# Early first-pass maxima extended to the whole first group, PE filler matmuls around the stage boundary, bias copies moved to ScalarE

A Trainium2 kernel in raw Bass, reviewed for correctness before it was run.

## The reference

~~~python
import numpy as np
import jax
import jax.numpy as jnp
def _softmax(x, axis=-1):
    return jax.nn.softmax(x, axis=axis)
def _gelu(x):
    return jax.nn.gelu(x, approximate=True)
def _silu(x):
    return jax.nn.silu(x)
def _sigmoid(x):
    return jax.nn.sigmoid(x)
def _layernorm(x, axis=-1, eps=1e-05):
    m = jnp.mean(x, axis=axis, keepdims=True)
    v = jnp.var(x, axis=axis, keepdims=True)
    return (x - m) / jnp.sqrt(v + eps)
def _scatter_add(tgt, idx, src, axis=0):
    return tgt.at[idx].add(src)
def _segment_sum(src, seg, n):
    return jax.ops.segment_sum(src, seg, n)
kernel_name = 'mk_seq_postln_d1_jaxref_r4_68da40'
def setup_inputs(seed: int=0):
    np.random.seed(seed)
    _w = jnp.asarray
    def _L0_attn_setup():
        import jax, jax.numpy as jnp
        from jax import lax
        import numpy as np
        import math
        EMBED_DIM = 256
        NUM_HEADS = 16
        REDUCTION = 2
        key = jax.random.key(seed)
        ks = jax.random.split(key, 11)
        B, N, C = (2, 1024, EMBED_DIM)
        s = 1.0 / math.sqrt(C)
        return {'x': jax.random.normal(ks[0], (B, N, C), jnp.float32), 'q_w': jax.random.normal(ks[1], (C, C), jnp.float32) * s, 'q_b': jax.random.normal(ks[2], (C,), jnp.float32) * s, 'k_w': jax.random.normal(ks[3], (C, C), jnp.float32) * s, 'k_b': jax.random.normal(ks[4], (C,), jnp.float32) * s, 'v_w': jax.random.normal(ks[5], (C, C), jnp.float32) * s, 'v_b': jax.random.normal(ks[6], (C,), jnp.float32) * s, 'conv_w': jax.random.normal(ks[7], (C, 1, 3), jnp.float32) * 0.5, 'conv_b': jax.random.normal(ks[8], (C,), jnp.float32) * 0.1, 'out_w': jax.random.normal(ks[9], (C, C), jnp.float32) * s, 'out_b': jax.random.normal(ks[10], (C,), jnp.float32) * s}
    _L0_attn_in = _L0_attn_setup()
    def _L0_ffn_setup():
        import jax, jax.numpy as jnp
        import numpy as np
        B, S, H, F, G = (8, 512, 256, 1024, 128)
        EPS = 1e-05
        def _dequant(q, scales, g):
            K, N = q.shape
            w = (q.astype(jnp.float32) - 128.0).reshape(K // g, g, N) * scales[:, None, :]
            return w.reshape(K, N)
        key = jax.random.key(seed)
        ks = jax.random.split(key, 8)
        x = jax.random.normal(ks[0], (B, S, H), dtype=jnp.float32)
        ln_gamma = jnp.ones((H,), jnp.float32)
        ln_beta = jnp.zeros((H,), jnp.float32)
        fc1_q = jax.random.randint(ks[1], (H, F), 0, 64, dtype=jnp.int32)
        fc2_q = jax.random.randint(ks[2], (F, H), 0, 64, dtype=jnp.int32)
        fc1_scales = jax.random.uniform(ks[3], (H // G, F), jnp.float32) * 0.02 + 0.001
        fc2_scales = jax.random.uniform(ks[4], (F // G, H), jnp.float32) * 0.02 + 0.001
        fc1_bias = jax.random.normal(ks[5], (F,), jnp.float32) * 0.02
        fc2_bias = jax.random.normal(ks[6], (H,), jnp.float32) * 0.02
        return {'x': x, 'ln_gamma': ln_gamma, 'ln_beta': ln_beta, 'fc1_q': fc1_q, 'fc1_scales': fc1_scales, 'fc1_bias': fc1_bias, 'fc2_q': fc2_q, 'fc2_scales': fc2_scales, 'fc2_bias': fc2_bias}
    _L0_ffn_in = _L0_ffn_setup()
    _d = {'L0_attn_x': _L0_attn_in['x'], 'L0_attn_q_w': _L0_attn_in['q_w'], 'L0_attn_q_b': _L0_attn_in['q_b'], 'L0_attn_k_w': _L0_attn_in['k_w'], 'L0_attn_k_b': _L0_attn_in['k_b'], 'L0_attn_v_w': _L0_attn_in['v_w'], 'L0_attn_v_b': _L0_attn_in['v_b'], 'L0_attn_conv_w': _L0_attn_in['conv_w'], 'L0_attn_conv_b': _L0_attn_in['conv_b'], 'L0_attn_out_w': _L0_attn_in['out_w'], 'L0_attn_out_b': _L0_attn_in['out_b'], 'L0_ffn_ln_gamma': _L0_ffn_in['ln_gamma'], 'L0_ffn_ln_beta': _L0_ffn_in['ln_beta'], 'L0_ffn_fc1_q': _L0_ffn_in['fc1_q'], 'L0_ffn_fc1_scales': _L0_ffn_in['fc1_scales'], 'L0_ffn_fc1_bias': _L0_ffn_in['fc1_bias'], 'L0_ffn_fc2_q': _L0_ffn_in['fc2_q'], 'L0_ffn_fc2_scales': _L0_ffn_in['fc2_scales'], 'L0_ffn_fc2_bias': _L0_ffn_in['fc2_bias']}
    _x0 = _d['L0_attn_x']
    _d['L0_attn_x'] = jax.random.normal(jax.random.fold_in(jax.random.key(seed), 1), (8, 2048, 256), dtype=_x0.dtype)
    del _x0
    return _d
def reference(L0_attn_x, L0_attn_q_w, L0_attn_q_b, L0_attn_k_w, L0_attn_k_b, L0_attn_v_w, L0_attn_v_b, L0_attn_conv_w, L0_attn_conv_b, L0_attn_out_w, L0_attn_out_b, L0_ffn_ln_gamma, L0_ffn_ln_beta, L0_ffn_fc1_q, L0_ffn_fc1_scales, L0_ffn_fc1_bias, L0_ffn_fc2_q, L0_ffn_fc2_scales, L0_ffn_fc2_bias):
    def _L0_attn_ref(x, q_w, q_b, k_w, k_b, v_w, v_b, conv_w, conv_b, out_w, out_b):
        import jax, jax.numpy as jnp
        from jax import lax
        import numpy as np
        import math
        EMBED_DIM = 256
        NUM_HEADS = 16
        REDUCTION = 2
        B, N, C = x.shape
        H = NUM_HEADS
        D = C // H
        scale = 1.0 / math.sqrt(D)
        q = x @ q_w.T + q_b
        xd = jnp.transpose(x, (0, 2, 1))
        xd = lax.conv_general_dilated(xd, conv_w, window_strides=(REDUCTION,), padding=[(1, 1)], feature_group_count=C, dimension_numbers=('NCH', 'OIH', 'NCH'))
        xd = xd + conv_b[None, :, None]
        xd = jnp.transpose(xd, (0, 2, 1))
        k = xd @ k_w.T + k_b
        v = xd @ v_w.T + v_b
        Nk = k.shape[1]
        q = q.reshape(B, N, H, D).transpose(0, 2, 1, 3)
        k = k.reshape(B, Nk, H, D).transpose(0, 2, 1, 3)
        v = v.reshape(B, Nk, H, D).transpose(0, 2, 1, 3)
        att = jnp.einsum('bhnd,bhmd->bhnm', q, k) * scale
        att = jax.nn.softmax(att, axis=-1)
        out = jnp.einsum('bhnm,bhmd->bhnd', att, v)
        out = out.transpose(0, 2, 1, 3).reshape(B, N, C)
        return out @ out_w.T + out_b
    def _L0_ffn_ref(x, ln_gamma, ln_beta, fc1_q, fc1_scales, fc1_bias, fc2_q, fc2_scales, fc2_bias):
        import jax, jax.numpy as jnp
        import numpy as np
        B, S, H, F, G = (8, 512, 256, 1024, 128)
        EPS = 1e-05
        def _dequant(q, scales, g):
            K, N = q.shape
            w = (q.astype(jnp.float32) - 128.0).reshape(K // g, g, N) * scales[:, None, :]
            return w.reshape(K, N)
        residual = x
        mu = jnp.mean(x, axis=-1, keepdims=True)
        var = jnp.mean(jnp.square(x - mu), axis=-1, keepdims=True)
        h = (x - mu) * jax.lax.rsqrt(var + EPS) * ln_gamma + ln_beta
        hf = h.reshape(-1, H)
        w1 = _dequant(fc1_q, fc1_scales, G)
        y = hf @ w1 + fc1_bias
        y = jax.nn.silu(y)
        w2 = _dequant(fc2_q, fc2_scales, G)
        z = y @ w2 + fc2_bias
        return residual + 0.5 * z.reshape(residual.shape)
    x = L0_attn_x
    x = _layernorm(x + _L0_attn_ref(x, L0_attn_q_w, L0_attn_q_b, L0_attn_k_w, L0_attn_k_b, L0_attn_v_w, L0_attn_v_b, L0_attn_conv_w, L0_attn_conv_b, L0_attn_out_w, L0_attn_out_b), axis=-1)
    x = _layernorm(x + _L0_ffn_ref(x, L0_ffn_ln_gamma, L0_ffn_ln_beta, L0_ffn_fc1_q, L0_ffn_fc1_scales, L0_ffn_fc1_bias, L0_ffn_fc2_q, L0_ffn_fc2_scales, L0_ffn_fc2_bias), axis=-1)
    return x
_drawn_inputs = setup_inputs
def setup_inputs(seed=0):
    import zlib
    import numpy as np
    out = dict(_drawn_inputs(seed))
    spreads = {'L0_ffn_ln_gamma': (1.0, 0.2), 'L0_ffn_ln_beta': (0.0, 0.1)}
    factors = {'L0_attn_q_b': 26.569,
     'L0_attn_k_b': 200.0,
     'L0_attn_v_b': 3.293,
     'L0_attn_conv_b': 2.745,
     'L0_attn_out_b': 2.714,
     'L0_ffn_fc1_bias': 63.989,
     'L0_ffn_fc2_bias': 200.0}
    for name, (base, spread) in spreads.items():
        noise = np.random.default_rng([zlib.crc32(name.encode()), seed]).standard_normal(out[name].shape)
        drawn = base * np.exp(spread * noise) if base else spread * noise
        out[name] = jnp.asarray(drawn.astype(out[name].dtype))
    for name, factor in factors.items():
        out[name] = (out[name] * factor).astype(out[name].dtype)
    return out
~~~

## The kernel before

This version passed the check below.

Parts that the change does not touch are left out, as marked.

~~~python
from contextlib import ExitStack
import concourse.bass as bass
from concourse import mybir
F32 = mybir.dt.float32
F32R = mybir.dt.float32r
I32 = mybir.dt.int32
ALU = mybir.AluOpType
ACT = mybir.ActivationFunctionType
AX = mybir.AxisListType
P = 128
B, N, C = 8, 2048, 256
H, D = 16, 16
NK = N // 2
F = 1024
QB = 512
NB = B * N // QB
BPB = N // QB
CC = C // P
FC = F // P
TT = QB // P
KB = QB // 2
KT = NK // P
G = 4
HG = H // G
KROWS = 3 * D
HALF = P // 2
VC = 2 * D
DEN = NB * H // P
STEPS = G * KT
LEAD = 14
EARLY = 5
EPS = 1e-5
QB_C, KB_C, VB_C, CB_C, GA_C, BE_C, CW_C, B1_C = 0, 2, 4, 6, 8, 10, 12, 18
NCOLS = B1_C + FC
OB_R, B2_R, S1_R, S2_R = 0, C, 2 * C, 2 * C + CC * F
NROWS = S2_R + FC * C
def build_layer(nc, x, x_c, wq_t, wk_t, wv_t, wo_t, w1_q, w2_q, cols, rows, out):
    x_blk = x.rearrange("(n t p) c -> n p t c", t=TT, p=P)
    out_blk = out.rearrange("(n t p) c -> n p t c", t=TT, p=P)
    scratch = lambda name, shape: nc.dram_tensor(name, shape, F32, kind="Internal").ap()
    q_hi_d, q_lo_d = scratch("q_hi_d", [NB, C, QB]), scratch("q_lo_d", [NB, C, QB])
    k_hi_d, k_lo_d = scratch("k_hi_d", [B, C, NK]), scratch("k_lo_d", [B, C, NK])
    v_d = scratch("v_d", [B, P, G, KT * HG * D])
    x_cols = x_c.rearrange("b (c p) n -> b p c n", p=P)
    o_d = scratch("o_d", [NB, H, VC, QB])
    rden_d = scratch("rden_d", [NB, H, QB])
    all_dens = o_d.rearrange("n h c t -> (n h) c t")[:, D, :].rearrange("(k p) t -> k p t", p=P)
    all_rdens = rden_d.rearrange("n h t -> (n h) t").rearrange("(k p) t -> k p t", p=P)
    with ExitStack() as whole:
        keep = lambda name, shape, dt=F32: whole.enter_context(nc.sbuf_tensor(name, shape, dt))
        col = keep("col", [P, NCOLS])
        ident = keep("ident", [P, P])
# ... lines 53 to 55 left out
        b1 = keep("b1", [P, FC])
        ob = keep("ob", [P, TT, C])
        b2_half = keep("b2_half", [P, TT, C])
        qb_scaled = keep("qb_scaled", [P, CC])
        minus_half = keep("minus_half", [P, TT])
        with ExitStack() as until_finish:
            room = lambda name, shape, dt=F32: until_finish.enter_context(nc.sbuf_tensor(name, shape, dt, side="right"))
            q_s = [room(f"q_s{g}", [P, 2, QB], F32R) for g in range(G)]
            k_s = [room(f"k_s{g}", [P, 2, NK], F32R) for g in range(G)]
            v_s = [room(f"v_s{g}", [P, KT, HG, VC]) for g in range(G)]
            q_loaded = [until_finish.enter_context(nc.semaphore(f"q_loaded{g}")) for g in range(G)]
            kv_loaded = [until_finish.enter_context(nc.semaphore(f"kv_loaded{g}")) for g in range(G)]
            w_int, w_s = room("w_int", [P, CC, F], I32), room("w_s", [P, CC, F])
            w1_f = room("w1_f", [P, CC, F])
            first_ps = [until_finish.enter_context(nc.psum_tensor(f"first_ps{i}", [P, 2, NK // 2], F32)) for i in range(2)]
            half_max = [room(f"half_max{i}", [P, 2, 2 * TT, 2]) for i in range(2)]
            first_mm, first_used = (until_finish.enter_context(nc.semaphore(n)) for n in ("first_mm", "first_used"))
            w_loaded = until_finish.enter_context(nc.semaphore("w_loaded"))
            with ExitStack() as until_attention:
                wq, wk, wv = (until_attention.enter_context(nc.sbuf_tensor(n, [P, CC, C], F32, side="right")) for n in ("wq", "wk", "wv"))
                project(nc, locals())
            two = range(2)
            mark = lambda name: whole.enter_context(nc.semaphore(name))
# ... lines 79 to 92 left out
def stage(nc):
    ctx = ExitStack()
    sb = lambda name, shape, dt=F32: ctx.enter_context(nc.sbuf_tensor(name, shape, dt))
    ps = lambda name, shape: ctx.enter_context(nc.psum_tensor(name, shape, F32))
    sem = lambda name: ctx.enter_context(nc.semaphore(name))
    return ctx, sb, ps, sem
def load_q(sp, e, n, g):
    for h in range(2):
        for r, src in enumerate((e["q_hi_d"], e["q_hi_d"], e["q_lo_d"])):
            heads = src[n][g * HG * D:(g + 1) * HG * D, :].rearrange("(a h d) t -> h d a t", h=2, d=D)
            at = h * HALF + r * D
            sp.dma_start(e["q_s"][g][at:at + D, :, :].bitcast(F32), heads[h]).then_inc(e["q_loaded"][g], 16)
def load_kv(sp, e, b, g):
    for h in range(2):
        for r, src in enumerate((e["k_hi_d"], e["k_lo_d"], e["k_hi_d"])):
            heads = src[b][g * HG * D:(g + 1) * HG * D, :].rearrange("(a h d) t -> h d a t", h=2, d=D)
            at = h * HALF + r * D
            sp.dma_start(e["k_s"][g][at:at + D, :, :].bitcast(F32), heads[h]).then_inc(e["kv_loaded"][g], 16)
    vs = e["v_d"][b][:, g, :].rearrange("p (a d) -> p a d", d=D)
    sp.dma_start(e["v_s"][g][:, :, :, :].rearrange("p t h c -> p (t h) c")[:, :, 0:D], vs).then_inc(e["kv_loaded"][g], 16)
# ... lines 113 to 122 left out
def load_w1(pool, e):
    pool.dma_start(e["w_int"][:, :, :], e["w1_q"].rearrange("(a p) n -> p a n", p=P)).then_inc(e["w_loaded"], 16)
    for c in range(CC):
        scales = e["rows"][:, S1_R + c * F:S1_R + (c + 1) * F]
        pool.dma_start(e["w_s"][:, c, :], scales.to_broadcast([P, F])).then_inc(e["w_loaded"], 16)
def load_w2(pool, e):
    pool.dma_start(e["w_int"][:, :, :].rearrange("p c n -> p (c n)").rearrange("p (a n) -> p a n", n=C),
                 e["w2_q"].rearrange("(a p) n -> p a n", p=P)).then_inc(e["w_loaded"], 16)
    for c in range(CC):
        scales = e["rows"][:, S2_R + c * F:S2_R + (c + 1) * F]
        pool.dma_start(e["w_s"][:, c, :], scales.to_broadcast([P, F])).then_inc(e["w_loaded"], 16)
def project(nc, e):
    x_cols, col, wq, wk, wv, qb_scaled, v_s = (e[k] for k in ("x_cols", "col", "wq", "wk", "wv", "qb_scaled", "v_s"))
# ... lines 136 to 140 left out
    with ctx:
# ... lines 142 to 168 left out
        ST = 5 * 16
        CU = 2 * CC
# ... lines 171 to 178 left out
        def _(sp):
# ... lines 180 to 208 left out
            for j in range(1, BPB):
                load(0, j)
            sp.dma_start(row[:, :], e["rows"][:, 0:S1_R]).then_inc(ob_loaded, 16)
            sp.dma_start(wo[:, :, :], by_row(e["wo_t"])).then_inc(ob_loaded, 16)
            with sp.Fori(0, B - 1) as b:
# ... lines 214 to 233 left out
            for i in two:
                sp.wait_ge(stored[i], 1 + ST * NB // 2)
        @block.tensor
        def _(pe):
            def products(b, j):
                m, i = BPB * b + j, j % 2
                pe.wait_ge(x_loaded[j], 16 * (b + 1))
                for h in range(CC):
                    pe.wait_ge(q_up, CC * m + h + 1)
                    for c in range(CC):
                        last = pe.matmul(q_ps[h][:, :], wq[:, c, h * P:(h + 1) * P], x_t[j][:, c, :],
                                         start=c == 0, stop=c == CC - 1)
                    last.then_inc(q_mm, 1)
                pe.wait_ge(conv_up, 1 + CU * m + CU)
                pe.wait_ge(k_up, 1 + CC * m)
                for h in range(CC):
                    for c in range(CC):
                        last = pe.matmul(k_ps[:, h, :], wk[:, c, h * P:(h + 1) * P], conv[i][:, c, :],
                                         start=c == 0, stop=c == CC - 1)
                last.then_inc(k_mm, 1)
                pe.wait_ge(v_up, 3 + 2 * m)
                for t in range(KB // P):
                    for c in range(CC):
                        last = pe.matmul(v_ps[:, t, :], conv[i][:, c, t * P:(t + 1) * P], wv[:, c, :],
                                         start=c == 0, stop=c == CC - 1)
                last.then_inc(v_mm, 1)
            pe.wait_ge(wqkv_loaded, 3 * 16)
            each_block(pe, products)
            def bias_rows():
                pe.wait_ge(consts, 3)
                pe.wait_ge(ob_loaded, 2 * 16)
                pe.wait_ge(vb_up, CC)
                pe.wait_ge(q_up, CC * NB + CC)
                pe.matmul(bias_ps[:, 1, :], half[:, :], row[:, B2_R:B2_R + C], start=True, stop=True).then_inc(bias_up, 1)
                for c in range(CC):
                    pe.matmul(bias_ps[:, 0, :], vb_wide[:, c, :], wo[:, c, :], start=c == 0, stop=False)
                pe.matmul(bias_ps[:, 0, :], ones[0:1, :], row[:, OB_R:OB_R + C], start=False, stop=True).then_inc(bias_up, 1)
            pe.wait_ge(q_loaded[0], 6 * 16)
            pe.wait_ge(kv_loaded[0], 7 * 16)
            for part in range(EARLY):
                t, a = part // 2, part % 2
                for keys in two:
                    if part > 0:
                        pe.wait_ge(first_used, 2 * (part - 1) + keys + 1)
                    for h in two:
                        at = slice(h * HALF, h * HALF + KROWS)
                        last = pe.matmul(first_ps[keys][:, h, :], q_s[0][at, a, t * P:(t + 1) * P],
                                         k_s[0][at, a, keys * 512:(keys + 1) * 512], start=True, stop=True)
                    last.then_inc(first_mm, 1)
                if part == 0:
                    bias_rows()
            pe.sem_inc(first_used, 2)
        @block.scalar
        def _(act):
            def products_out(b, j):
                m, i = BPB * b + j, j % 2
                act.wait_ge(lo_up, 1 + 2 * m)
                for h in range(CC):
                    act.wait_ge(q_mm, 1 + CC * m + h + 1 + CC)
                    nc.scalar.activation(q_f[i][:, h, :], q_ps[h][:, :], ACT.Identity,
                                         bias=qb_scaled[:, h:h + 1], scale=float(D) ** -0.5).then_inc(q_up, 1)
                act.wait_ge(k_mm, m + 1)
                for h in range(CC):
                    nc.scalar.activation(k_f[i][:, h, :], k_ps[:, h, :], ACT.Identity,
                                         bias=col[:, KB_C + h:KB_C + h + 1]).then_inc(k_up, 1)
                act.wait_ge(stored[i], 1 + BPB * ST // 2 * b + ST * (j // 2))
                act.wait_ge(v_mm, 1 + m + 2)
                nc.scalar.activation(v_f[i][:, :, :, :].rearrange("p g t x -> p t g x"),
                                     v_ps[:, :, :].rearrange("p t (g x) -> p t g x", g=G), ACT.Copy).then_inc(v_up, 2)
            act.sem_inc(q_up, CC)
            act.wait_ge(qb_up, 1)
            each_block(act, products_out)
        @block.vector
        def _(dve):
            def convolve(b, j):
                m, i = BPB * b + j, j % 2
                dve.wait_ge(conv_up, 1 + CU * m)
                dve.wait_ge(v_mm, 1 + m)
                dve.wait_ge(x_loaded[j], 16 * (b + 1))
                w = lambda c, k: col[:, CW_C + 3 * c + k:CW_C + 3 * c + k + 1]
                for c in range(CC):
                    dve.tensor_scalar(acc[0][:, c, :], x_t[j][:, c, 0:QB:2], w(c, 1), col[:, CB_C + c:CB_C + c + 1],
                                      ALU.mult, ALU.add).then_inc(acc_up, 1)
                for c in range(CC):
                    dve.wait_ge(acc_up, 2 * CC * m + c + 1)
                    dve.scalar_tensor_tensor(out=acc[1][:, c, :], in0=x_t[j][:, c, 1:QB:2], scalar=w(c, 2),
                                             in1=acc[0][:, c, :], op0=ALU.mult, op1=ALU.add).then_inc(acc_up, 1)
                for c in range(CC):
                    dve.wait_ge(acc_up, 2 * CC * m + CC + c + 1)
                    dve.scalar_tensor_tensor(out=conv[i][:, c, 1:KB], in0=x_t[j][:, c, 1:QB - 1:2], scalar=w(c, 0),
                                             in1=acc[1][:, c, 1:KB], op0=ALU.mult, op1=ALU.add).then_inc(conv_up, 1)
                    if j == 0:
                        dve.tensor_copy(conv[i][:, c, 0:1], acc[1][:, c, 0:1]).then_inc(conv_up, 1)
                    else:
# ... lines 328 to 330 left out
            def upper_halves(b, j):
# ... lines 332 to 334 left out
                dve.tensor_copy(q_hi[i][:, :, :], q_f[i][:, :, :]).then_inc(hi_up, 1)
                dve.wait_ge(k_up, 1 + CC * m + CC)
                dve.tensor_copy(k_hi[i][:, :, :], k_f[i][:, :, :]).then_inc(hi_up, 1)
            for g in range(G):
                dve.memset(v_s[g][:, :, :, :], 1.0).then_inc(ones_up, 1)
            dve.wait_ge(col_loaded, 16)
            dve.tensor_scalar(qb_scaled[:, :], col[:, QB_C:QB_C + CC], float(D) ** -0.5, None, ALU.mult).then_inc(qb_up, 1)
            dve.wait_ge(consts, 3)
            for c in range(CC):
                dve.tensor_scalar(vb_wide[:, c, :], ones[:, :], col[:, VB_C + c:VB_C + c + 1], None,
                                  ALU.mult).then_inc(vb_up, 1)
            convolve(0, 0)
            with dve.Fori(0, B - 1) as b:
                for j in range(BPB):
                    convolve(b + (j + 1) // BPB, (j + 1) % BPB)
                    upper_halves(b, j)
            for j in range(BPB):
                if j + 1 < BPB:
                    convolve(B - 1, j + 1)
                upper_halves(B - 1, j)
            for part in range(EARLY):
                t, a = part // 2, part % 2
                for keys in two:
                    dve.wait_ge(first_mm, 2 * part + keys + 1)
                    dve.reduce_max(half_max[0][:, :, a * TT + t, keys], first_ps[keys][:, :, :], AX.X).then_inc(first_used, 1)
            dve.wait_ge(bias_up, 2)
            dve.tensor_copy(b2_half[:, :, :], bias_ps[:, 1, :].unsqueeze(1).to_broadcast([P, TT, C]))
            dve.tensor_copy(ob[:, :, :], bias_ps[:, 0, :].unsqueeze(1).to_broadcast([P, TT, C]))
        @block.gpsimd
        def _(pool):
            pool.memset(ones[:, :], 1.0).then_inc(consts, 1)
            pool.memset(half[:, :], 0.5).then_inc(consts, 1)
            pool.memset(minus_half[:, :], -0.5).then_inc(consts, 1)
            pool.memset(ident[:, :], 0.0).then_inc(masked, 1)
            pool.wait_ge(masked, 1)
            pool.affine_select(out=ident[:, :], in_=ident[:, :], compare_op=ALU.not_equal, fill=1.0, base=0,
                               pattern=[[-1, P]], channel_multiplier=1).then_inc(masked, 1)
            pool.wait_ge(masked, 2)
            for g in range(G):
                for h in range(2):
                    pool.memset(k_s[g][h * HALF + 2 * D:(h + 1) * HALF, :, :].bitcast(F32), 1.0).then_inc(masked, 1)
            pool.wait_ge(masked, 2 + 2 * G)
            with pool.Fori(0, B) as b:
                for j in range(BPB):
                    m, i = BPB * b + j, j % 2
                    pool.wait_ge(stored[i], 1 + BPB * ST // 2 * b + ST * (j // 2))
                    pool.wait_ge(hi_up, 2 * m + 1)
                    pool.tensor_tensor(q_lo[i][:, :, :], q_f[i][:, :, :], q_hi[i][:, :, :].bitcast(F32),
                                       ALU.subtract).then_inc(lo_up, 1)
# ... lines 384 to 386 left out
def attention(nc, e):
    o_d, all_dens, all_rdens, ident, q_s, k_s, v_s, q_loaded, kv_loaded = (
        e[k] for k in ("o_d", "all_dens", "all_rdens", "ident", "q_s", "k_s", "v_s", "q_loaded", "kv_loaded"))
    x_res, num, rden, r1, x1, hid, h_hi, h_lo, shift, stats, mv, var_e, rstd, wo, ob, b2_half, minus_half = (
        e[k] for k in ("x_res", "num", "rden", "r1", "x1", "hid", "h_hi", "h_lo", "shift", "stats", "mv", "var_e", "rstd",
                       "wo", "ob", "b2_half", "minus_half"))
    in_loaded, st, pw, shifted, attn_up, xob_up, proj_mm, r1_up, x1_up, x1b_up, hid_up, ht_mm, hhi_up, hlo_up = (
        e[k] for k in ("in_loaded", "st", "pw", "shifted", "attn_up", "xob_up", "proj_mm", "r1_up", "x1_up", "x1b_up",
                       "hid_up", "ht_mm", "hhi_up", "hlo_up"))
    col, b1, w_int, w_s, w1_f, w_loaded = (e[k] for k in ("col", "b1", "w_int", "w_s", "w1_f", "w_loaded"))
    w1_hi, w1_lo, w2_hi, w2_lo = (e[k] for k in ("w1_hi", "w1_lo", "w2_hi", "w2_lo"))
    first_ps, half_max, first_mm, first_used = (e[k] for k in ("first_ps", "half_max", "first_mm", "first_used"))
    ctx, sb, ps, sem = stage(nc)
    with ctx:
        two, groups = range(2), range(G)
        RING = 3
        DEEP = 3
        probs = [sb(f"probs{i}", [P, HG, QB]) for i in range(DEEP)]
        SQ = 32
        neg_max = [sb(f"neg_max{i}", [P, SQ], F32R) for i in two]
        max_row = [sb(f"max_row{i}", [P, SQ]) for i in two]
        o_sb = [sb("o_sb0", [P, QB])[:, :], hid[:, 0:QB // C, :].rearrange("p a c -> p (a c)")]
        dens = [w_s[:, k // 2, k % 2 * QB:(k % 2 + 1) * QB] for k in range(DEN - 1)]
        score_ps = [ps(f"score_ps{i}", [P, QB]) for i in range(RING)]
        pv_ps = ps("pv_ps", [P, QB])
        m_loaded = [sem(f"m_loaded{g}") for g in groups]
        o_stored = [sem(f"o_stored{i}") for i in two]
        maxed, blank, row_up = (sem(n) for n in ("maxed", "neg_max_blank", "row_up"))
        scored, exped, pv_done, o_up = (sem(n) for n in ("scored", "exped", "pv_done", "o_up"))
        den_loaded, rden_up, rden_stored = sem("early_den_loaded"), sem("early_rden_up"), sem("early_rden_stored")
        begun = sem("sp_begun2")
        w_up, w_used, b1_mm, b1_up = sem("w_up"), sem("w_used"), sem("b1_mm"), sem("b1_up")
        QL, KVL, ML, OS = 6 * 16, 7 * 16, 2 * (P // SQ) * 16, 16
        half_rows = range(2)
        LD = (1 + 2 * CC) * 16
        ROWS_AT = STEPS - 7
        warm = sb("warm", [P, 1])
        FIRSTS = 2 * STEPS * NB
        TURN = (2 * KT - 1 - LEAD) % KT
        CUT = (QB * 5 // 8, QB * 3 // 8)
        def bank(k):
            return score_ps[k % RING]
        block = ctx.enter_context(nc.Block())
        @block.sync
        def _(sp):
# ... lines 432 to 440 left out
            def one_block(n, refill, next_kv):
                for g in groups:
                    if refill and next_kv is None:
                        sp.wait_ge(scored, 4 * (STEPS * n + KT * (g + 1)))
                        sp.wait_ge(begun, 1)
                        load_q(sp, e, n + 1, g)
                    elif refill:
                        sp.wait_ge(pv_done, STEPS * n + KT * (g + 1) + DEEP)
                        sp.wait_ge(begun, 1)
                        load_kv(sp, e, next_kv, g)
# ... lines 451 to 493 left out
            for i in two:
                sp.wait_ge(o_stored[i], 1 + OS * NB * G // 2)
        @block.tensor
        def _(pe):
            def first(n, part, u):
# ... lines 499 to 506 left out
                if h == 0:
                    pe.wait_ge(first_used, 2 * (STEPS * n + part) + keys + 1)
                at = slice(h * HALF, h * HALF + KROWS)
                done = pe.matmul(first_ps[keys][:, h, :], q_s[g][at, a, t * P:(t + 1) * P],
                                 k_s[g][at, a, keys * 512:(keys + 1) * 512], start=True, stop=True)
                if h == 1:
                    done.then_inc(first_mm, 1)
            def score(n, s, u):
                n, s = (n + 1, s - STEPS) if s >= STEPS else (n, s)
                g, t, a, h = s // KT, s % KT, u // 2, u % 2
# ... lines 517 to 521 left out
                pe.matmul(bank(k)[:, :], k_s[g][at, a, t * P:(t + 1) * P],
                          q_s[g][at, a, :], start=True, stop=True).then_inc(scored, 1)
            def weigh(n, s, part):
                g, t = s // KT, s % KT
                k = STEPS * n + s
                if part == 0:
                    if t == 0:
                        pe.wait_ge(o_up, 1 + G * n + g)
                    pe.wait_ge(exped, 4 * (k + 1) + RING)
                queries = slice(0, CUT[s % 2]) if part == 0 else slice(CUT[s % 2], QB)
                for h in range(HG):
                    last = pe.matmul(pv_ps[h * VC:(h + 1) * VC, queries], v_s[g][:, t, h, :], probs[k % DEEP][:, h, queries],
                                     start=t == 0 and part == 0, stop=t == KT - 1, skip_group_check=True)
                if part == 1:
                    last.then_inc(pv_done, 1)
            def again(s, keys):
                if s == STEPS - LEAD and keys == 0:
                    pe.wait_ge(first_used, FIRSTS + 2)
                for h in range(2):
                    at = slice(h * HALF, h * HALF + KROWS)
                    pe.matmul(first_ps[1][:, h, :], q_s[G - 1][at, 0, 0:P], k_s[G - 1][at, 0, keys * 512:(keys + 1) * 512],
                              start=True, stop=True)
            def first_rows(t):
                if t == 0:
                    pe.wait_ge(attn_up, 1)
                    pe.wait_ge(first_used, FIRSTS + 1)
                for c in range(CC):
                    last = pe.matmul(first_ps[0][:, t // 2, t % 2 * C:(t % 2 + 1) * C], num[0][:, c, t * P:(t + 1) * P],
# ... lines 550 to 552 left out
            def hidden_bias():
                pe.wait_ge(w_used, 1)
                pe.wait_ge(first_used, FIRSTS + 2)
                for f in range(FC):
                    for c in range(CC):
# ... lines 558 to 567 left out
            def firsts(n, s, keys, more):
                if more or s + LEAD < STEPS:
                    first(n, s + LEAD, 2 * keys)
                    first(n, s + LEAD, 2 * keys + 1)
                else:
                    again(s, keys)
            def two_steps(n, s, more):
                follow = more or s + 2 < STEPS
                score(n, s + 1, 1)
                score(n, s + 1, 2)
                weigh(n, s, 0)
                firsts(n, s, 0, more)
                score(n, s + 1, 3)
                if follow:
                    score(n, s + 2, 0)
                firsts(n, s, 1, more)
                if follow:
                    score(n, s + 2, 1)
                weigh(n, s, 1)
                weigh(n, s + 1, 0)
                if follow:
                    score(n, s + 2, 2)
                    score(n, s + 2, 3)
                firsts(n, s + 1, 0, more)
                weigh(n, s + 1, 1)
                if follow:
                    score(n, s + 3, 0)
                firsts(n, s + 1, 1, more)
            def one_block(n, more):
                for s in range(0, STEPS, 2):
                    two_steps(n, s, more)
                    for r in (s, s + 1):
                        if not more and ROWS_AT <= r < ROWS_AT + TT:
                            first_rows(r - ROWS_AT)
            pe.sem_inc(exped, RING)
            for part in range(EARLY, LEAD):
                for u in range(4):
                    first(0, part, u)
            for k in range(HG + 1):
                score(0, k // HG, k % HG)
            for n in range(NB):
                one_block(n, n < NB - 1)
            hidden_bias()
            first_hidden()
        @block.scalar
        def _(act):
            def exps(n, s):
                n, s = (n + 1, 0) if s == STEPS else (n, s)
                k = STEPS * n + s
                act.wait_ge(pv_done, k + 1)
                for u in range(HG):
                    act.wait_ge(scored, 4 * k + u + 1)
                    nc.scalar.activation(probs[k % DEEP][:, u, :], bank(4 * k + u)[:, :], ACT.Exp).then_inc(exped, 1)
            def one_block(n, more):
                for s in range(STEPS):
                    if more or s + 1 < STEPS:
                        exps(n, s + 1)
                    if s % KT == KT - 1:
                        g = s // KT
                        act.wait_ge(o_stored[g % 2], 1 + OS * 2 * n + OS * (g // 2))
                        act.wait_ge(pv_done, STEPS * n + s + 1 + DEEP)
                        nc.scalar.activation(o_sb[g % 2][:, :], pv_ps[:, :], ACT.Copy).then_inc(o_up, 1)
            act.sem_inc(pv_done, DEEP)
            exps(0, 0)
            for n in range(NB):
                one_block(n, n < NB - 1)
            act.wait_ge(shifted[1], 1)
            act.wait_ge(o_stored[1], 1 + OS * NB * G // 2)
            for t in range(TT):
                nc.scalar.activation(hid[:, t, :], x1[:, t, :], ACT.Identity, bias=shift[1][:, t:t + 1],
                                     scale=rstd[1][:, t:t + 1]).then_inc(hid_up, 1)
            for c in range(CC):
                act.wait_ge(ht_mm, 1 + c + 1)
                nc.scalar.activation(h_hi[:, c, :], first_ps[1][:, c, :], ACT.Copy).then_inc(hhi_up, 1)
            nc.scalar.activation(warm[:, :], ident[:, 0:1], ACT.Silu)
        @block.vector
        def _(dve):
            def maxima(n, part):
                g, r = part // KT % G, part % KT
                t, a = r // 2, r % 2
                for keys in half_rows:
                    dve.wait_ge(first_mm, 2 * (STEPS * n + part) + keys + 1)
                    dve.reduce_max(half_max[g % 2][:, :, a * TT + t, keys], first_ps[keys][:, :, :], AX.X)\
                        .then_inc(first_used, 1)
                if r == KT - 1:
                    dve.wait_ge(first_used, 2 * (STEPS * n + part + 1) + 2)
                    halves = half_max[g % 2][:, :, :, :].rearrange("p h c k -> p (h c) k")
                    dve.tensor_reduce(neg_max[g % 2][:, 0:TT * HG], halves, AX.X, ALU.max, negate=True)\
                        .then_inc(maxed, 1)
            def rows(n, s):
                g = (s - TURN) // KT + 1
                n, g = (n + 1, 0) if g == G else (n, g)
                slot, full = (g - 2, n + 1) if g >= 2 else (g + 2, n)
                dve.wait_ge(m_loaded[slot], 1 + ML * full)
                dve.wait_ge(maxed, G * n + g + 1)
                dve.transpose(max_row[g % 2][:, :], neg_max[g % 2][:, :].bitcast(F32)).then_inc(row_up, 1)
            def first_statistics(k, src):
                for t in range(TT):
                    dve.bn_stats(stats[k][:, t, :], src[:, t, :]).then_inc(st[k], 1)
                dve.drain()
                for t in range(TT):
                    dve.bn_aggr(mv[k][:, t, :], stats[k][:, t, :]).then_inc(st[k], 1)
                dve.wait_ge(st[k], 2 * TT)
                dve.tensor_scalar(var_e[k][:, :], mv[k][:, :, 1], EPS, None, ALU.add).then_inc(st[k], 1)
            def one_block(n, more):
                for s in range(STEPS):
                    if more or s + LEAD < STEPS:
                        maxima(n, s + LEAD)
                    if s % KT == TURN and (more or s + KT < STEPS):
                        rows(n, s)
            for i in two:
                dve.memset(neg_max[i][:, :].bitcast(F32), 0.0).then_inc(blank, 1)
            dve.wait_ge(blank, 2)
            for part in range(EARLY, LEAD):
                maxima(0, part)
                if part - LEAD == TURN - KT:
                    rows(0, part - LEAD)
            with dve.Fori(0, NB - 1) as n:
                one_block(n, True)
            one_block(NB - 1, False)
            dve.wait_ge(den_loaded, 16 * (DEN - 1))
            for k in range(DEN - 1):
                dve.reciprocal(dens[k][:, :], dens[k][:, :]).then_inc(rden_up, 1)
            dve.wait_ge(xob_up, 1)
            for a in two:
                dve.wait_ge(proj_mm, a + 1)
                dve.tensor_tensor(r1[:, 2 * a:2 * a + 2, :], first_ps[0][:, a, :].rearrange("p (t c) -> p t c", c=C),
                                  x_res[0][:, 2 * a:2 * a + 2, :], ALU.add).then_inc(r1_up, 1)
            dve.wait_ge(r1_up, 1 + 2)
            first_statistics(0, r1)
            dve.wait_ge(pw[0], 1)
            for t in range(TT):
                dve.tensor_scalar(x1[:, t, :], r1[:, t, :], mv[0][:, t, 0:1], rstd[0][:, t:t + 1],
                                  ALU.subtract, ALU.mult).then_inc(x1_up, 1)
            dve.wait_ge(x1_up, TT)
            first_statistics(1, x1)
            dve.wait_ge(pw[1], 1)
            dve.scalar_tensor_tensor(out=shift[1][:, :], in0=mv[1][:, :, 0], scalar=-1.0, in1=rstd[1][:, :],
# ... lines 706 to 713 left out
        def _(pool):
            pool.wait_ge(scored, 4 * STEPS)
            load_w1(pool, e)
            pool.wait_ge(w_loaded, 3 * 16)
# ... lines 718 to 722 left out
            for c in range(CC):
                pool.wait_ge(w_up, CC + c + 1)
                pool.tensor_tensor(w_s[:, c, :], w1_f[:, c, :], col[:, GA_C + c:GA_C + c + 1].to_broadcast([P, F]),
                                   ALU.mult).then_inc(w_up, 1)
            for c in range(CC):
# ... lines 728 to 734 left out
            FH = FC // CC
# ... lines 736 to 747 left out
            for c in range(CC):
                pool.wait_ge(w_up, 7 * CC + c + 1)
                half = slice(c * FH, (c + 1) * FH)
                pool.tensor_tensor(w2_lo[:, half, :].rearrange("p a n -> p (a n)"), w_s[:, c, :],
                                   w2_hi[:, half, :].rearrange("p a n -> p (a n)").bitcast(F32), ALU.subtract).then_inc(w_up, 1)
            for j in two:
                pool.wait_ge(in_loaded[j], LD)
                pool.tensor_tensor(num[j][:, :, :], num[j][:, :, :], rden[j][:, :, :], ALU.mult).then_inc(attn_up, 1)
                pool.tensor_tensor(x_res[j][:, :, :], x_res[j][:, :, :], ob[:, :, :], ALU.add).then_inc(xob_up, 1)
            for k in two:
                pool.wait_ge(st[k], 2 * TT + 1)
                pool.tensor_tensor(rstd[k][:, :], var_e[k][:, :], minus_half[:, :], ALU.pow).then_inc(pw[k], 1)
            pool.wait_ge(x1_up, TT)
            pool.tensor_tensor(e["x1_b2_0"][:, :, :], x1[:, :, :], b2_half[:, :, :], ALU.add).then_inc(x1b_up, 1)
def finish(nc, e):
    x_blk, out_blk, o_d, rden_d, all_dens, all_rdens, ident, wo = (
# ... lines 764 to 772 left out
    with ctx:
        two = range(2)
        RING = FC
        UNROLL = 4
# ... lines 777 to 793 left out
        LD = (1 + 2 * CC) * 16
        SN = 2 * TT + 1
        LAST = NB + 1
        TURNS = (NB - 4) // UNROLL
# ... lines 798 to 817 left out
        def _(sp):
# ... lines 819 to 838 left out
            for j in two:
                sp.wait_ge(out_stored[j], 1 + 16 * NB // 2)
        @block.tensor
        def _(pe):
# ... lines 843 to 868 left out
            def fc2(n, j, part):
                if part == 0:
                    pe.wait_ge(alo_up, FC * n + FC + RING)
                    pe.wait_ge(r3_up, 1 + 2 * n)
                t, half = part // 2, part % 2
# ... lines 874 to 895 left out
        @block.scalar
        def _(act):
            def hidden_hi(n):
                act.wait_ge(fc1_mm, 1 + FC * n)
                for c in range(CC):
                    act.wait_ge(ht_mm, 1 + CC * n + c + 1)
                    nc.scalar.activation(h_hi[:, c, :], ht_ps[c][:, :], ACT.Copy).then_inc(hhi_up, 1)
            def silu(n, f):
                act.wait_ge(alo_up, FC * n + f + 1)
                act.wait_ge(fc1_mm, 1 + FC * n + f + 1)
                nc.scalar.activation(act_f[f % RING][:, :], fc1_ps[f % 2][:, :], ACT.Silu,
                                     bias=b1[:, f:f + 1]).then_inc(act_up, 1)
            def normalise(n, k, src, dst, up):
                act.wait_ge(shifted[k], n + 1)
                for t in range(TT):
                    nc.scalar.activation(dst[:, t, :], src[:, t, :], ACT.Identity, bias=shift[k][:, t:t + 1],
                                         scale=rstd[k][:, t:t + 1]).then_inc(up, 1)
            def body(r):
                n = r.n
                for f in range(FC):
                    if r.has(0):
                        silu(n, f)
                    if f == 2 and r.has(-2):
                        act.wait_ge(out_stored[r.buf(-2)], 1 + 16 * r.pair(-2))
                        normalise(n - 2, 2, r3, y_out[r.buf(-2)], y_up)
                    if f == 4 and r.has(1):
                        act.wait_ge(ht_mm, 1 + CC * n + CC)
                        normalise(n + 1, 1, x1, hid, hid_up)
                if r.has(1):
# ... lines 925 to 929 left out
        def _(dve):
# ... lines 931 to 966 left out
            def upper(n, j, f):
                if f == 0:
                    dve.wait_ge(fc2_mm, 2 * n + 1)
                dve.wait_ge(act_up, FC * n + f + 3)
                dve.tensor_copy(a_hi[j][:, f, :], act_f[f % RING][:, :]).then_inc(ahi_up, 1)
            def body(r):
                n = r.n
# ... lines 974 to 1010 left out
        def _(pool):
# ... lines 1012 to 1018 left out
            def body(r):
# ... lines 1020 to 1036 left out
                if r.has(2):
                    pool.tensor_tensor(x_in[j][:, :, :], x_in[j][:, :, :], ob[:, :, :], ALU.add).then_inc(xob_up, 1)
                tile(5)
                if r.has(1):
# ... lines 1041 to 1046 left out
def kernel(L0_attn_x, L0_attn_q_w, L0_attn_q_b, L0_attn_k_w, L0_attn_k_b, L0_attn_v_w, L0_attn_v_b, L0_attn_conv_w,
# ... lines 1048 to 1070 left out
    args = {k: nc.dram_tensor(k + "_in", v.shape, mybir.dt.from_np(v.dtype), kind="ExternalInput").ap()
            for k, v in arrays.items()}
    out = nc.dram_tensor("y_out_d", (B * N, C), F32, kind="ExternalOutput").ap()
# ... lines 1074 to 1077 left out
~~~

## The change

The change moves all eight first-pass parts of group 0 (`EARLY = 8`) into the projection stage. The attention stage can then negate and transpose the first maxima at once and have the max row loaded sooner. Repeated matmuls whose results nobody reads keep the tensor engine busy while it would otherwise wait for VectorE's reductions or for the max row. The two bias-row copies go from VectorE to the idle ScalarE, and the first three score products are issued one part earlier.

~~~diff
--- before.py
+++ after.py
@@ -27,9 +27,9 @@
 VC = 2 * D
 DEN = NB * H // P
 STEPS = G * KT
 LEAD = 14
-EARLY = 5
+EARLY = 8
 EPS = 1e-5
 QB_C, KB_C, VB_C, CB_C, GA_C, BE_C, CW_C, B1_C = 0, 2, 4, 6, 8, 10, 12, 18
 NCOLS = B1_C + FC
 OB_R, B2_R, S1_R, S2_R = 0, C, 2 * C, 2 * C + CC * F
@@ -267,10 +267,16 @@
                 pe.matmul(bias_ps[:, 1, :], half[:, :], row[:, B2_R:B2_R + C], start=True, stop=True).then_inc(bias_up, 1)
                 for c in range(CC):
                     pe.matmul(bias_ps[:, 0, :], vb_wide[:, c, :], wo[:, c, :], start=c == 0, stop=False)
                 pe.matmul(bias_ps[:, 0, :], ones[0:1, :], row[:, OB_R:OB_R + C], start=False, stop=True).then_inc(bias_up, 1)
+            def repeated(times):
+                for _ in range(times):
+                    for h, to in enumerate((q_ps[1][:, :], k_ps[:, :, :].rearrange("p c n -> p (c n)"))):
+                        at = slice(h * HALF, h * HALF + KROWS)
+                        pe.matmul(to, q_s[0][at, 0, 0:P], k_s[0][at, 0, 0:QB], start=True, stop=True)
             pe.wait_ge(q_loaded[0], 6 * 16)
             pe.wait_ge(kv_loaded[0], 7 * 16)
+            pe.wait_ge(k_up, 1 + CC * NB)
             for part in range(EARLY):
                 t, a = part // 2, part % 2
                 for keys in two:
                     if part > 0:
@@ -279,10 +285,14 @@
                         at = slice(h * HALF, h * HALF + KROWS)
                         last = pe.matmul(first_ps[keys][:, h, :], q_s[0][at, a, t * P:(t + 1) * P],
                                          k_s[0][at, a, keys * 512:(keys + 1) * 512], start=True, stop=True)
                     last.then_inc(first_mm, 1)
+                    if part > 0:
+                        repeated(3)
                 if part == 0:
                     bias_rows()
+                    repeated(14)
+            repeated(8)
             pe.sem_inc(first_used, 2)
         @block.scalar
         def _(act):
             def products_out(b, j):
@@ -302,8 +312,11 @@
                                      v_ps[:, :, :].rearrange("p t (g x) -> p t g x", g=G), ACT.Copy).then_inc(v_up, 2)
             act.sem_inc(q_up, CC)
             act.wait_ge(qb_up, 1)
             each_block(act, products_out)
+            act.wait_ge(bias_up, 2)
+            nc.scalar.activation(b2_half[:, :, :], bias_ps[:, 1, :].unsqueeze(1).to_broadcast([P, TT, C]), ACT.Copy)
+            nc.scalar.activation(ob[:, :, :], bias_ps[:, 0, :].unsqueeze(1).to_broadcast([P, TT, C]), ACT.Copy)
         @block.vector
         def _(dve):
             def convolve(b, j):
                 m, i = BPB * b + j, j % 2
@@ -356,11 +369,8 @@
                 t, a = part // 2, part % 2
                 for keys in two:
                     dve.wait_ge(first_mm, 2 * part + keys + 1)
                     dve.reduce_max(half_max[0][:, :, a * TT + t, keys], first_ps[keys][:, :, :], AX.X).then_inc(first_used, 1)
-            dve.wait_ge(bias_up, 2)
-            dve.tensor_copy(b2_half[:, :, :], bias_ps[:, 1, :].unsqueeze(1).to_broadcast([P, TT, C]))
-            dve.tensor_copy(ob[:, :, :], bias_ps[:, 0, :].unsqueeze(1).to_broadcast([P, TT, C]))
         @block.gpsimd
         def _(pool):
             pool.memset(ones[:, :], 1.0).then_inc(consts, 1)
             pool.memset(half[:, :], 0.5).then_inc(consts, 1)
@@ -599,12 +609,22 @@
                     for r in (s, s + 1):
                         if not more and ROWS_AT <= r < ROWS_AT + TT:
                             first_rows(r - ROWS_AT)
             pe.sem_inc(exped, RING)
+            def repeated(times):
+                for _ in range(times):
+                    for h in range(2):
+                        at = slice(h * HALF, h * HALF + KROWS)
+                        pe.matmul(score_ps[h][:, :], q_s[0][at, 0, 0:P], k_s[0][at, 0, 0:QB], start=True, stop=True)
             for part in range(EARLY, LEAD):
                 for u in range(4):
                     first(0, part, u)
-            for k in range(HG + 1):
+                    if u % 2 == 1 and part < LEAD - 1:
+                        repeated(3)
+                if part == LEAD - 2:
+                    for k in range(RING):
+                        score(0, 0, k)
+            for k in range(RING, HG + 1):
                 score(0, k // HG, k % HG)
             for n in range(NB):
                 one_block(n, n < NB - 1)
             hidden_bias()
@@ -649,12 +669,15 @@
                     dve.wait_ge(first_mm, 2 * (STEPS * n + part) + keys + 1)
                     dve.reduce_max(half_max[g % 2][:, :, a * TT + t, keys], first_ps[keys][:, :, :], AX.X)\
                         .then_inc(first_used, 1)
                 if r == KT - 1:
-                    dve.wait_ge(first_used, 2 * (STEPS * n + part + 1) + 2)
-                    halves = half_max[g % 2][:, :, :, :].rearrange("p h c k -> p (h c) k")
-                    dve.tensor_reduce(neg_max[g % 2][:, 0:TT * HG], halves, AX.X, ALU.max, negate=True)\
-                        .then_inc(maxed, 1)
+                    negated(n, part)
+            def negated(n, part):
+                g = part // KT % G
+                dve.wait_ge(first_used, 2 * (STEPS * n + part + 1) + 2)
+                halves = half_max[g % 2][:, :, :, :].rearrange("p h c k -> p (h c) k")
+                dve.tensor_reduce(neg_max[g % 2][:, 0:TT * HG], halves, AX.X, ALU.max, negate=True)\
+                    .then_inc(maxed, 1)
             def rows(n, s):
                 g = (s - TURN) // KT + 1
                 n, g = (n + 1, 0) if g == G else (n, g)
                 slot, full = (g - 2, n + 1) if g >= 2 else (g + 2, n)
@@ -677,12 +700,12 @@
                         rows(n, s)
             for i in two:
                 dve.memset(neg_max[i][:, :].bitcast(F32), 0.0).then_inc(blank, 1)
             dve.wait_ge(blank, 2)
+            negated(0, KT - 1)
+            rows(0, TURN - KT)
             for part in range(EARLY, LEAD):
                 maxima(0, part)
-                if part - LEAD == TURN - KT:
-                    rows(0, part - LEAD)
             with dve.Fori(0, NB - 1) as n:
                 one_block(n, True)
             one_block(NB - 1, False)
             dve.wait_ge(den_loaded, 16 * (DEN - 1))
~~~

## The check

The check is the build for the chip, then a run in the instruction-level simulator with its race detector on. The run must end, and the outputs must be finite and agree with the reference within bounds. The ways it can end:

A. it passes
B. a data race: two accesses to the same memory (SBUF, PSUM or DRAM) that nothing orders, a PSUM bank conflict among them
C. a semaphore race: a wait that different increments can meet, or an increment or clear that is not ordered with a wait and can change what the wait sees
D. deadlock or hang: instructions wait on each other for ever, whether the build finds the cycle, the simulator stops, or the run times out
E. NaN or inf turns up in an output or on the way
F. wrong values: finite, but they differ from the reference by more than the check allows
G. a read of memory that was never written or still holds another tile's data, or an access out of bounds
H. the build refuses the kernel: no space, an operand or instruction that the hardware rules do not allow, or a check of the builder such as low-precision accumulation
I. the chip stops the program with an error

## The review, before the run

**PSUM written by `repeated` in `project`.** The targets are `q_ps[1]` and `k_ps`, one full bank each.
- ScalarE is the last reader of both. The new `pe.wait_ge(k_up, 1 + CC * NB)` asks for 65, the same value VectorE's `1 + CC * m + CC` reaches at m=31, so it can be met.
- For `q_ps[1]`, `bias_rows()` waits `q_up >= CC * NB + CC` = 66, and the first `repeated(14)` comes after it. The `repeated(3)` calls run only for part > 0.
- The two row tiles (partitions 0 and 64) write different banks. The PSUM page requires that of concurrent row tiles.

**`bias_ps`: the place that deserves the least trust.** Its allocation is not shown.
- `first_ps` takes 4 banks and `q_ps[0]`, `q_ps[1]`, `k_ps`, `v_ps` take 4, so `bias_ps` must share one.
- The old code waited only on `q_up` before writing it, and kept using `first_ps` before VectorE read it. That rules out `k_ps`, `v_ps` and `first_ps`, and leaves one of the `q_ps` banks.
- If it were `q_ps[1]`, `repeated(14)` would overwrite the bias rows while ScalarE copies them. Choosing `q_ps[1]` and adding a wait to gain `k_ps` fits `bias_ps` lying on `q_ps[0]`.

**Bias copies on ScalarE.** `act.wait_ge(bias_up, 2)` covers both PE groups. PE needs only ScalarE's finished `q_up` and `k_up`, SP loads, `consts` and `vb_up`, so there is no cycle. Shapes are `[P, 4, 256]` on both sides with fp32 output. `ob` and `b2_half` are read only in later stages, behind the block end the old VectorE copies also relied on.

**`first_mm` / `first_used` counts.**
- `project` gives 16 increments to `first_mm`. It gives 16 to `first_used`, plus `pe.sem_inc(first_used, 2)`, making 18.
- Attention part 8 waits 17 and 18 for the two halves, and `maxima(0, 8)` waits `first_mm` 17 and 18.
- `negated(0, 7)` waits 2*8+2 = 18, already reached and not yet passed, because VectorE itself issues the later increments.
- Total parts are 8 + 6 + 31*32 + 18 = 1024, so the `FIRSTS + 2` waits still hold.

**Indices.** Parts 0..7 give t 0..3 and a 0..1. All eight columns and both key halves of `half_max[0]` are written before the reduce reads them.

**First max row.** TURN = (15-14)%8 = 1, so `rows(0, TURN - KT)` is `rows(0, -7)`. That gives g = 0, slot 2, full 0, the call the old loop made at part 7. It waits `maxed >= 1`, which `negated` has just supplied, and `m_loaded[2] >= 1` as before. The blanking of `neg_max` still comes first.

**Scores issued early.** The range 8..13 contains LEAD-2 = 12, so scores 0..2 are issued once, and 3 and 4 follow part 13.
- Score 0 needs the row from `rows(0, -7)`, which together with `negated` is now VectorE's first work after the blanking. It does not depend on part 13, so no deadlock.
- Scores 0..2 use the three ring credits from `pe.sem_inc(exped, RING)`. Score 3 needs one exp, which ScalarE can do after score 0.

**`score_ps` in attention.** `repeated` writes banks 0 and 1 only up to the end of part 12, before any score. The `part < LEAD - 1` guard suppresses it in part 13, when ScalarE may be reading. Row tile h matches the later score u = h in each bank.

**SBUF reads by `repeated`.** It reads rows h*64..h*64+47 of `q_s[0]` and `k_s[0]`, after `q_loaded[0]` and `kv_loaded[0]`. The max row is an extra contraction row beyond `KROWS`, so its DMA is disjoint. `again` already reads `q_s[G - 1]` the same way near a row load. Refill of `q_s[0]` waits `scored >= 32`, set by later in-order PE work.

**Build and numerics.** Filler operands have shapes 48x128 and 48x512 into 128x512, with `start` and `stop` both true. Used values come from the same operations, apart from an fp32 Copy on another engine.

Chances: A 87%, B 5%, C 1%, D 3%, E 0.5%, F 1.5%, G 0.5%, H 1%, I 0.5%.

Forecast: A

## The result

The version passed the check. It also gave the right result on a Trainium2 chip.

## An earlier try

An earlier version of this change failed with a data race:

~~~text
PsumBankConflict: PSUM bank conflict (core 0): PE WRITE(score_ps1) and the earlier PE WRITE(score_ps1) both use PSUM bank 5, partitions 0-31, and nothing orders them: the earlier instruction is PE instruction #627 and engine PE is only synchronized with PE instructions through #606. PSUM collision: two Tensor Engine matmuls from different row tiles (stationary operands at SBUF partitions 0 and 64, tiling mode 64x128) write the same PSUM bank quadrant (partitions 0-127 and 0-127) without ordering. The PE array runs different row tiles of one tiling mode concurrently; on trn2 this is NRT error 1004 (PSUM_COLLISION) at 4 or more fp32 columns per matmul and silently wrong sums at 1-2 columns. Order the two with a semaphore wait, or put them on different banks. (neuron-cc's scheduler fences such pairs, in a pass concourse does not run; Tile serializes the accesses to each PSUM bank.)
Prior Instruction I-2455 :  PE Matmult out=[dt.float32@score_ps1_set:[[512, 128], [1, 512]]] in=[dt.float32r@k_s0_set:[[2048, 48], [1, 512]], dt.float32r@q_s0_set:[[1024, 48], [1, 128]]] start_tensor_calc=True stop_tensor_calc=True tile_size=(64, 128) tile_position=(0, 0) 
[cut]
~~~

From that version to this one:

~~~diff
--- before.py
+++ after.py
@@ -608,19 +608,19 @@
                     two_steps(n, s, more)
                     for r in (s, s + 1):
                         if not more and ROWS_AT <= r < ROWS_AT + TT:
                             first_rows(r - ROWS_AT)
             pe.sem_inc(exped, RING)
             def repeated(times):
                 for _ in range(times):
                     for h in range(2):
                         at = slice(h * HALF, h * HALF + KROWS)
-                        pe.matmul(score_ps[1 + h][:, :], q_s[0][at, 0, 0:P], k_s[0][at, 0, 0:QB], start=True, stop=True)
+                        pe.matmul(score_ps[h][:, :], q_s[0][at, 0, 0:P], k_s[0][at, 0, 0:QB], start=True, stop=True)
             for part in range(EARLY, LEAD):
                 for u in range(4):
                     first(0, part, u)
                     if u % 2 == 1 and part < LEAD - 1:
                         repeated(3)
                 if part == LEAD - 2:
                     for k in range(RING):
                         score(0, 0, k)
             for k in range(RING, HG + 1):
~~~

## Which parts matter

Each of these was run through the same check:

- the change without its part at lines 271 to 285 (from `pe.wait_ge(q_loaded[0], 6 * 16)`) of the kernel before: passed the check
- the change without its part at lines 653 to 684 (from `dve.wait_ge(first_used, 2 * (STEPS * n + part + 1) + 2)`) of the kernel before: deadlocked ("DeadlockException: Deadlock detected! / simulate(): machine quiescent with 11 timeline(s) still parked — deadlock: /   core 0 I-1267: parked on SemWait { wait: SyncWait { sync_type: semaphore, id: 166, ant_name: Some("row_up"), wait_mode: sem_ge_imm, wait_value: Some(2), wait_reg: None }, receive_overhead_ns: 0 }")

## Why

**Row tiles on the score banks.** This is the place an earlier try broke. Its filler wrote `score_ps[1 + h]`, so the matmul on partitions 0-47 (h=0) went to `score_ps1`. In `score`, u=1 gives `h = u % 2` = 1, partition 64, and `bank(1)` is the same `score_ps1`.

The tool names that bank, stationary operands at partitions 0 and 64, and "nothing orders them". Its printed prior instruction takes 128 columns of `q_s0` and 512 of `k_s0`, which is the filler's shape. By the code, `score_ps2` paired filler h=1 with score u=2 (h=0) in the same way; the message shows only the first bank.

The two versions differ in one line. `score_ps[h]` puts row tile 0 on bank 0 and row tile 64 on bank 1, as scores 0 and 1 do. Score 2 uses bank 2, which the filler never touches. Program order on PE alone does not settle such a pair: the Trainium skill's PSUM page says different row tiles may not access one bank at the same time and that software must order them.

Score 3 returns to bank 0 from row tile 64. By `pe.sem_inc(exped, RING)` only three scores have free credit, so the fourth needs a real exp. That exp follows `scored`, so score 0 is complete. The wait inside `score` is left out above, so this is inferred.

**Filler against live scores.** `part < LEAD - 1` gives part 12 its filler before scores 0..2 are issued, and part 13 none. Without the guard, part 13 would write banks 0 and 1 while ScalarE may be reading them (not run).

**The first max row.** With `EARLY = 8` the attention loop starts at part 8, so part 7 never passes through `maxima` there. `negated(0, KT - 1)` and `rows(0, TURN - KT)` replace what that part did. The 16 maxima of `project` plus `pe.sem_inc(first_used, 2)` make 18, exactly what `negated` waits for: 2*(7+1)+2.

The run without this part decides it. The old condition `part - LEAD == TURN - KT` holds only at part 7, outside `range(EARLY, LEAD)`. On PE, scores 0..2 stand before part 13; on VectorE, `maxima(0, 13)` stands before the next `rows` call. The scores need the row (their wait is in lines left out, so this is inferred), that row is never transposed, and VectorE waits for part 13.

Even past that point, the next call, `rows(0, 1)`, has g=1 and waits `maxed >= 2`. Only part 15 has raised `maxed` before it, to 1. The tool shows an instruction parked on `row_up`, wait value 2; the line holding that wait is not printed.

**Filler in `project`.** `k_ps` is guarded by `pe.wait_ge(k_up, 1 + CC * NB)` = 65, reached after ScalarE's last read at m=31. `q_ps[1]` is guarded by the `q_up` wait for 66 in `bias_rows()`. That `q_up` count comes before the last `k_up` in ScalarE's order, so it would not cover `k_ps`; filler without the `k_up` wait was not run. The run without lines 271 to 285 removed the filler calls and the wait together and passed. It shows that results do not depend on them, not that the wait is unnecessary.

**Bias copies.** `act.wait_ge(bias_up, 2)` covers both PE groups, and the readers of `ob` and `b2_half` lie in later stages.

**Not settled.** The allocation of `bias_ps` is left out. The pass shows that the detector saw no conflict with the filler, not which bank it has. What orders the filler ending `project` before the filler beginning `attention`, should they share banks with different row tiles, is not printed either; the block boundary is the likely answer.

## On a chip

The result line says this version also gave the right result on a Trainium2 chip, so correctness there does not rest on the simulator alone. Nothing shown says whether the filler keeps the tensor engine's clock up or saves time, and the number of chip runs is not given.

## The review in hindsight

The forecast was right. The decisive step was "Row tile h matches the later score u = h in each bank", together with the note that row tiles 0 and 64 write different banks in `project`. The first is the relation the earlier try violated. It follows from `h = u % 2` and `bank(k)`, and does not lean on program order on PE.

The second useful step was that `rows(0, -7)`, together with `negated`, is "VectorE's first work after the blanking" and "does not depend on part 13, so no deadlock". The run with that part reverted deadlocked, and the code shows the very dependence it ruled out.

It gave least trust to `bias_ps`, argued by elimination because the allocation is not printed, and that point is still not settled. The score banks, where the earlier try broke, were treated late and in one short paragraph.

There is one real gap. It checked row tiles within each stage but not across the boundary, where `repeated(8)` ends `project` and new filler opens `attention`, possibly on the same physical banks with other row tiles. The pass shows no conflict there, but the review gave no line for it.

## What to carry to other kernels

When filler matmuls are added, check for each PSUM bank which row tiles wrote it earlier, not only last, and which writes it next. If the row tiles differ, in one tiling mode and on the same bank quadrant, order the two, for example with a semaphore wait that covers the completion of the earlier matmul or with an explicit drain, or put them on different banks, even though both writers are on the tensor engine and the filler's result is never read. When a loop's start index moves, find every action tied to one particular trip and make sure that something still performs it before the first instruction that depends on it.
